# Tail of the expert stage: the last expert's down projection reordered, its scaled PSUM evacuation shared between the scalar and vector engines

A Trainium2 kernel in raw Bass, reviewed for correctness before it was run.

## The reference

~~~python
import numpy as np
import jax
import jax.numpy as jnp
def _softmax(x, axis=-1):
    return jax.nn.softmax(x, axis=axis)
def _gelu(x):
    return jax.nn.gelu(x, approximate=True)
def _silu(x):
    return jax.nn.silu(x)
def _sigmoid(x):
    return jax.nn.sigmoid(x)
def _layernorm(x, axis=-1, eps=1e-05):
    m = jnp.mean(x, axis=axis, keepdims=True)
    v = jnp.var(x, axis=axis, keepdims=True)
    return (x - m) / jnp.sqrt(v + eps)
def _scatter_add(tgt, idx, src, axis=0):
    return tgt.at[idx].add(src)
def _segment_sum(src, seg, n):
    return jax.ops.segment_sum(src, seg, n)
kernel_name = 'mk_flamingo_gated_d1_seqx_r4_724227'
def setup_inputs(seed: int=0):
    np.random.seed(seed)
    _w = jnp.asarray
    def _rec_inputs():
        import jax
        import jax.numpy as jnp
        _rk = jax.random.key(seed)
        x = -0.000125 + 0.9999 * jax.random.normal(jax.random.fold_in(_rk, 1), (4, 512, 512), jnp.float32)
        _lenS = 512 - jax.random.randint(jax.random.fold_in(_rk, 7), (4,), 0, max(1, 512 // 4) + 1, jnp.int32)
        _lenS2 = 512 - jax.random.randint(jax.random.fold_in(_rk, 8), (4,), 0, max(1, 512 // 4) + 1, jnp.int32)
        itok_BxS_13_99985 = jax.random.randint(jax.random.fold_in(_rk, 11), (4, 512), 13, 99986, jnp.int32)
        _ctx_2048P = jax.random.normal(jax.random.fold_in(_rk, 12), (4, 16, 512), jnp.float32)
        _ctx_2048c = jax.random.dirichlet(jax.random.fold_in(_rk, 512), 0.3 * jnp.ones((16,), jnp.float32), (4, 512))
        _ctx_2048t = jnp.einsum('bsk,bkd->bsd', _ctx_2048c, _ctx_2048P)
        _ctx_2048t = _ctx_2048t * jax.lax.rsqrt(jnp.mean(jnp.square(_ctx_2048t)) + 1e-12) * 0.953939
        ctx_2048 = 6.82029e-06 + 0.0200006 * (_ctx_2048t + 0.3 * jax.random.normal(jax.random.fold_in(_rk, 612), (4, 512, 512), jnp.float32))
        _g = jax.random.normal(jax.random.fold_in(_rk, 9001), (2, 1), jnp.float32)
        _g = jnp.sign(_g) * jnp.maximum(jnp.abs(_g), 1.0) + (_g == 0) * 1.0
        g_xattn = _g[0]
        g_ffn = _g[1]
        return (x, itok_BxS_13_99985, ctx_2048, g_xattn, g_ffn)
    x, itok_BxS_13_99985, ctx_2048, g_xattn, g_ffn = _rec_inputs()
    def _L0_xattn_setup():
        import jax, jax.numpy as jnp
        import numpy as np
        B, S, D = (4, 1024, 512)
        E = 4
        F = 2048 // E
        VOCAB = 25000
        key = jax.random.key(seed)
        k1, k2, k3, k4, k5 = jax.random.split(key, 5)
        hidden_states = jax.random.normal(k1, (B, S, D), dtype=jnp.float32)
        token_ids = jax.random.randint(k2, (B, S), 0, VOCAB, dtype=jnp.int64)
        Wg = jax.random.normal(k3, (E, F, D), dtype=jnp.float32) * 0.02
        Wu = jax.random.normal(k4, (E, F, D), dtype=jnp.float32) * 0.02
        Wd = jax.random.normal(k5, (E, D, F), dtype=jnp.float32) * 0.02
        return {'hidden_states': hidden_states, 'token_ids': token_ids, 'Wg': Wg, 'Wu': Wu, 'Wd': Wd}
    _L0_xattn_all = _L0_xattn_setup()
    _L0_xattn_in = {k: v for k, v in _L0_xattn_all.items() if k in ()}
    del _L0_xattn_all
    def _L0_ffn_setup():
        import jax, jax.numpy as jnp
        import numpy as np
        E = 16
        K = 2
        D = 512
        I = 352
        CAP = 256
        VOCAB = 32320
        key = jax.random.key(seed)
        ks = jax.random.split(key, 11)
        B, S = (4, 256)
        sd = 1.0 / np.sqrt(D)
        si = 1.0 / np.sqrt(I)
        return {'x': jax.random.normal(ks[0], (B, S, D), jnp.float32), 'input_ids': jax.random.randint(ks[1], (B, S), 0, VOCAB, dtype=jnp.int64), 'gate_w': jax.random.normal(ks[2], (E, D), jnp.float32) * sd, 'gate_b': jax.random.normal(ks[3], (E,), jnp.float32) * 0.01, 'W1': jax.random.normal(ks[4], (E, I, D), jnp.float32) * sd, 'W3': jax.random.normal(ks[5], (E, I, D), jnp.float32) * sd, 'W2': jax.random.normal(ks[6], (E, D, I), jnp.float32) * si, 'Ws1': jax.random.normal(ks[7], (I, D), jnp.float32) * sd, 'Ws3': jax.random.normal(ks[8], (I, D), jnp.float32) * sd, 'Ws2': jax.random.normal(ks[9], (D, I), jnp.float32) * si}
    _L0_ffn_all = _L0_ffn_setup()
    _L0_ffn_in = {k: v for k, v in _L0_ffn_all.items() if k in ('input_ids', 'gate_w', 'gate_b', 'W1', 'W3', 'W2', 'Ws1', 'Ws3', 'Ws2')}
    del _L0_ffn_all
    return {'x': x, 'itok_BxS_13_99985': itok_BxS_13_99985, 'ctx_2048': ctx_2048, 'g_xattn': g_xattn, 'g_ffn': g_ffn, 'L0_ffn_input_ids': _L0_ffn_in['input_ids'], 'L0_ffn_gate_w': _L0_ffn_in['gate_w'], 'L0_ffn_gate_b': _L0_ffn_in['gate_b'], 'L0_ffn_W1': _L0_ffn_in['W1'], 'L0_ffn_W3': _L0_ffn_in['W3'], 'L0_ffn_W2': _L0_ffn_in['W2'], 'L0_ffn_Ws1': _L0_ffn_in['Ws1'], 'L0_ffn_Ws3': _L0_ffn_in['Ws3'], 'L0_ffn_Ws2': _L0_ffn_in['Ws2']}
def reference(x, itok_BxS_13_99985, ctx_2048, g_xattn, g_ffn, L0_ffn_input_ids, L0_ffn_gate_w, L0_ffn_gate_b, L0_ffn_W1, L0_ffn_W3, L0_ffn_W2, L0_ffn_Ws1, L0_ffn_Ws3, L0_ffn_Ws2):
    import jax
    import jax.numpy as jnp
    def _L0_xattn_ref(hidden_states, token_ids, Wg, Wu, Wd):
        import jax, jax.numpy as jnp
        import numpy as np
        B, S, D = (4, 1024, 512)
        E = 4
        F = 2048 // E
        VOCAB = 25000
        tokens_per_expert = VOCAB // E
        tid = jnp.clip(token_ids, 0, VOCAB - 1)
        expert_ids = jnp.minimum(tid // tokens_per_expert, E - 1)
        out = jnp.zeros_like(hidden_states)
        for e in range(E):
            g = jax.nn.silu(jnp.einsum('bsd,fd->bsf', hidden_states, Wg[e]))
            u = jnp.einsum('bsd,fd->bsf', hidden_states, Wu[e])
            y = jnp.einsum('bsf,df->bsd', g * u, Wd[e])
            out = jnp.where((expert_ids == e)[..., None], y, out)
        return out
    def _L0_ffn_ref(x, input_ids, gate_w, gate_b, W1, W3, W2, Ws1, Ws3, Ws2):
        import jax, jax.numpy as jnp
        import numpy as np
        E = 16
        K = 2
        D = 512
        I = 352
        CAP = 256
        VOCAB = 32320
        shape = x.shape
        xt = x.reshape(-1, D)
        T = xt.shape[0]
        logits = xt.astype(jnp.float32) @ gate_w.astype(jnp.float32).T
        scores = jnp.sqrt(jax.nn.softplus(logits))
        _, idx = jax.lax.top_k(scores + gate_b, K)
        w = jnp.take_along_axis(scores, idx, axis=1)
        w = w / jnp.sum(w, axis=1, keepdims=True)
        e = idx.reshape(-1)
        onehot = jax.nn.one_hot(e, E, dtype=jnp.int32)
        pos = jnp.sum(onehot * (jnp.cumsum(onehot, axis=0) - 1), axis=1)
        valid = pos < CAP
        posc = jnp.where(valid, pos, 0)
        x_pairs = jnp.repeat(xt, K, axis=0)
        x_pairs = jnp.where(valid[:, None], x_pairs, 0.0)
        buf = jnp.zeros((E, CAP, D), xt.dtype).at[e, posc].add(x_pairs)
        g = jnp.einsum('ecd,eid->eci', buf, W1).astype(jnp.float32)
        u = jnp.einsum('ecd,eid->eci', buf, W3).astype(jnp.float32)
        h = (jax.nn.silu(g) * u).astype(xt.dtype)
        out = jnp.einsum('eci,edi->ecd', h, W2)
        y_pairs = out[e, posc] * (w.reshape(-1) * valid)[:, None]
        y = y_pairs.reshape(T, K, D).sum(axis=1)
        gs = jax.nn.silu((xt @ Ws1.T).astype(jnp.float32))
        us = (xt @ Ws3.T).astype(jnp.float32)
        shared = (gs * us).astype(xt.dtype) @ Ws2.T
        return (y + shared).astype(x.dtype).reshape(shape)
    x = x + jnp.tanh(g_xattn[0]) * _L0_xattn_ref(_layernorm(x, axis=-1), itok_BxS_13_99985, ctx_2048, ctx_2048, ctx_2048)
    x = x + jnp.tanh(g_ffn[0]) * _L0_ffn_ref(_layernorm(x, axis=-1), L0_ffn_input_ids, L0_ffn_gate_w, L0_ffn_gate_b, L0_ffn_W1, L0_ffn_W3, L0_ffn_W2, L0_ffn_Ws1, L0_ffn_Ws3, L0_ffn_Ws2)
    return x
_drawn_inputs = setup_inputs
def setup_inputs(seed=0):
    import zlib
    import numpy as np
    out = dict(_drawn_inputs(seed))
    spreads = {}
    factors = {}
    for name, (base, spread) in spreads.items():
        noise = np.random.default_rng([zlib.crc32(name.encode()), seed]).standard_normal(out[name].shape)
        drawn = base * np.exp(spread * noise) if base else spread * noise
        out[name] = jnp.asarray(drawn.astype(out[name].dtype))
    for name, factor in factors.items():
        out[name] = (out[name] * factor).astype(out[name].dtype)
    return out
~~~

## The kernel before

This version passed the check below.

Parts that the change does not touch are left out, as marked.

~~~python
import numpy as np
import concourse.bass as bass
from concourse import mybir
from contextlib import ExitStack
F32 = mybir.dt.float32
F32R = mybir.dt.float32r
BF16 = mybir.dt.bfloat16
I32 = mybir.dt.int32
ALU = mybir.AluOpType
ACT = mybir.ActivationFunctionType
AX = mybir.AxisListType
P = 128
TOK, D = 2048, 512
KD = D // P
NJ = TOK // P
E1, VOCAB1 = 4, 25000
NT = NJ + E1 - 1
E2, CAP = 16, 256
I_MLP = 352
NI = 3
IP = NI * P
LOG0 = I_MLP - 2 * P
TB = 4
NB = NJ // TB
BT = TB * P
NA = CAP // P
NQ = E2 * NA
EPS = 1e-5
PAD = TOK
C_TRI, C_LOW, C_ONE, C_IOTA = 0, P, 2 * P, 3 * P
C_TOKP, C_TOKJ = 4 * P, 4 * P + NJ
C_ID = C_TOKJ + NJ
C_KEEP = C_ID + P
C_EM = C_KEEP + E2 * NJ
C_SPARE = C_EM + E2
C_RANK = C_SPARE + NQ
C_END = C_RANK + NJ
# ... lines 38 to 51 left out
def gated_layer(nc, x, ids, ctx_t, gates, w13, w2, gate_b, const, out):
    stack = ExitStack()
    with stack:
        def sb(name, shape, dt=F32):
            return stack.enter_context(nc.sbuf_tensor(name, shape, dt))
        def sem(name):
            return stack.enter_context(nc.semaphore(name))
        halves_of_out = out.rearrange("t (h d) -> (t h) d", h=2)
        padded = nc.dram_tensor("padded", (NT * P, D), F32).ap()
        logit_rows = nc.dram_tensor("logit_rows", (TOK, E2), F32).ap()
        PC = KD * IP
        assert PC == NI * D
        SW = 3 * PC
        CX = E1 * KD * D
        slot0 = sb("slot0", [P, 2 * SW], F32R)
        arena = sb("arena", [P, 2 * CX + 4 * KD * P], F32R)
        SLOT = [(slot0[:, 0:SW], slot0[:, SW:2 * SW]),
# ... lines 69 to 73 left out
        BLK = 2 * KD * BT
# ... lines 75 to 109 left out
        idx2 = sb("idx2", [P, NQ, 2], I32)
        w_slot = sb("w_slot", [P, NQ])
        cur = sb("cur", [P, 8], I32)
        front = sb("front", [P, 4, D])
        xa, h = front[:, 0:2, :], front[:, 2:4, :]
        xb = sb("xb", [P, 2, D])
        s_sb = sb("s_sb", [P, NI * CAP])
        gu = sb("gu", [P, NI * CAP])
        xh_sb = sb("xh_sb", [P, 2, 2 * D])
        stats = sb("stats", [P, 2, 6])
# ... lines 120 to 127 left out
        y2 = [xh_sb[:, n // 2, (n % 2) * D:(n % 2 + 1) * D] for n in range(4)]
        y3 = [ys, xb]
        onehot1 = big_all[:, 0:NJ * P // 2].bitcast(BF16).rearrange("p (b n) -> p b n", n=P)
        onehot = [front[:, 2 * k:2 * k + 2, :].rearrange("p a d -> p (a d)").bitcast(BF16)
# ... lines 132 to 136 left out
        def bank(name):
            return stack.enter_context(nc.psum_tensor(name, [P, 512], F32))
        psT = [bank(f"psT{n}") for n in range(2)]
        psG = [bank(f"psG{n}") for n in range(4)]
        psY = [bank(f"psY{n}") for n in range(2)]
        def row_bank(j):
            return (psG[1], psG[2], psG[3], psY[1])[j][:, :] if j < TB else psT[j % 2][:, :]
        def row_tile(j):
            return ht[:, j % 4, :] if j % 8 < 4 else front[:, j % 4, :]
        def chunk_bank(n, m):
            return psG[2 * ((n + 1) % 2) + m][:, :]
# ... lines 148 to 151 left out
        w_hi = [sem(f"w_hi{c}") for c in range(3)]
        w_lo = [sem(f"w_lo{c}") for c in range(3)]
        ctx_here = [sem(f"ctx_here{n}") for n in range(E1)]
        ctx_hi_done, ctx_lo_done = sem("ctx_hi_done"), sem("ctx_lo_done")
# ... lines 156 to 158 left out
        chain = sem("chain")
        r1_tot, r1_pre, r1_hot, r1_src, r1_idx = (sem(f"r1_{n}") for n in ("tot", "pre", "hot", "src", "idx"))
        r2_tot, r2_pre, r2_hot, r2_src, r2_idx = (sem(f"r2_{n}") for n in ("tot", "pre", "hot", "src", "idx"))
        r2_whot, r2_wsrc, r2_w = (sem(f"r2_{n}") for n in ("whot", "wsrc", "w"))
        rank_hot, rank_src, rank_idx, rows_idx = (sem(n) for n in ("rank_hot", "rank_src", "rank_idx", "rows_idx"))
        padded_sent = [sem(f"padded_sent{n}") for n in range(2)]
        xa_here = [sem(f"xa_here{n}") for n in range(4)]
        xb_here = [sem(f"xb_here{n}") for n in range(2)]
        xh_sent = [sem(f"xh_sent{n}") for n in range(2)]
        stats_done, mv_done, newton, norm_ready = (sem(n) for n in ("stats_done", "mv_done", "newton", "norm_ready"))
        h_ready, hT_ps, hT_hi, hT_lo = (sem(n) for n in ("h_ready", "hT_ps", "hT_hi", "hT_lo"))
        p_ps, s_ready, gu_ready = (sem(n) for n in ("p_ps", "s_ready", "gu_ready"))
        gT_ps, gT_hi, gT_lo = (sem(n) for n in ("gT_ps", "gT_hi", "gT_lo"))
        half_hi = sem("half_hi")
        y_ps, x1_ready, xh_ready = sem("y_ps"), sem("x1_ready"), sem("xh_ready")
        ht_here = [sem(f"ht_here{n}") for n in range(8)]
        logits_sent, logits_here = sem("logits_sent"), sem("logits_here")
        bT_ps, bT_hi, bT_lo = sem("bT_ps"), sem("bT_hi"), sem("bT_lo")
        gate_ps, up_ps, silu_ready, hid_ready, hid_hi, hid_lo = (
            sem(n) for n in ("gate_ps", "up_ps", "silu_ready", "hid_ready", "hid_hi", "hid_lo"))
        log_copied, log_ps, log_ready = sem("log_copied"), sem("log_ps"), sem("log_ready")
        y2_ps, y2_copied = sem("y2_ps"), sem("y2_copied")
        y2_sent = [sem(f"y2_sent{n}") for n in range(4)]
        soft_in, soft = sem("soft_in"), sem("soft")
        g_here = [sem(f"g_here{n}") for n in range(4)]
        g_ps, g_hi, g_lo = sem("g_ps"), sem("g_hi"), sem("g_lo")
        up3_ps, silu3, hid3, hid3_hi, hid3_lo = (sem(n) for n in ("up3_ps", "silu3", "hid3", "hid3_hi", "hid3_lo"))
        y3_ps, y3_ready = sem("y3_ps"), sem("y3_ready")
        added = [sem(f"added{n}") for n in range(2)]
        block = stack.enter_context(nc.Block())
        def as_f32(ap):
            return ap.bitcast(F32)
        def landed(q, par):
            return 8 * q + 8 * (2 - par)
        def chunks(ap):
            return ap.rearrange("p (k t) -> p k t", k=KD)
        FIRST, LAST = -2, NT + 2
        SPLIT, ROWS0 = 8, 12
        def all_landed(eng, sent, q):
            for t in (q - 1, q):
                eng.wait_ge(sent[t % 2], landed(t, t % 2))
        def xa_of(t, par, known):
            return ys[:, par, :] if known in (0, 1) else xa[:, par, :]
        def xa_landed(eng, t, par, known):
            if known is not None and known < 2:
                eng.wait_ge(xa_here[known + 2], 16)
            else:
                eng.wait_ge(xa_here[par], landed(t, par))
        def stage1(eng, step):
            for t in range(FIRST, LAST):
                step(t, t % 2, t)
        def have(known, k):
            return known is None or 0 <= known + k < NT
        def had(known, k):
            return known is None or (known > FIRST and 0 <= known - 1 + k < NT)
# ... lines 214 to 221 left out
        def ctx_raw(e):
            if e < 2:
                return raw_flat[:, e * KD * D:(e + 1) * KD * D]
            return (ht if e == 2 else xh_sb)[:, :, :].rearrange("p a d -> p (a d)")
        def piece(ap, c):
            return ap[:, c * PC:(c + 1) * PC]
        @block.sync
        def _(sp):
            def load(s, c, known=True):
                if not (known and isinstance(s, int) and s == 0):
                    sp.wait_ge(w_lo[c], s)
                src = (w13[bass.ds(s, 1), :, c, :] if c < 2 else w2[bass.ds(s, 1), :, :])
                sp.dma_start(raw[:, c, :], src.rearrange("a p n -> (a p) n")).then_inc(raw_here[c], 16)
            sp.dma_start(cst[:, 0:C_ID], const[:, 0:C_ID]).then_inc(in_const, 16)
# ... lines 236 to 239 left out
            sp.wait_ge(zeroed, 1)
            for a, b in ((a, b) for a in range(NA) for b in range(2)):
                sp.dma_start(out[TOK + a * P:TOK + (a + 1) * P, b * D:(b + 1) * D], zeros[:, :]).then_inc(spare_sent, 16)
            sp.wait_ge(ctx_lo_done, E1)
# ... lines 244 to 263 left out
            load(E2, 2)
            for a in range(NA):
                sp.wait_ge(added[a], 16 * E2)
        @block.gpsimd
        def _(pool):
# ... lines 269 to 276 left out
            def gather_xa(t):
                if 4 <= t < 6:
                    pool.wait_ge(h_ready, t - 3)
                elif t >= 6:
                    pool.wait_ge(h_ready, t - 1)
                buf = ys[:, t % 2, :] if t in (2, 3) else xa[:, t % 2, :]
                pool.indirect_dma_start(buf, None, x, rows_of(t, 0)).then_inc(xa_here[t if t < 4 else t % 2], 16)
            def gather_xb(t):
                if t >= 2:
# ... lines 286 to 323 left out
                if t == NT - 1:
                    for j in range(TB, 2 * TB):
                        rank_gather(j)
                if t == NT:
                    for j in range(2 * TB, 3 * TB):
                        rank_gather(j)
            for j in range(3 * TB, NJ):
                rank_gather(j)
            for b in range(NB):
                send_logits(b)
            def send_y2(j):
                pool.wait_ge(y2_copied, j + 1)
                pool.indirect_dma_start(halves_of_out, ranked(1, j), y2[j % 4], None,
                                        compute_op=ALU.add).then_inc(y2_sent[j % 4], 16)
            for j in range(2 * TB):
                send_y2(j)
            def slots(q, col):
                return bass.IndirectOffsetOnAxis(ap=idx2[:, q, col:col + 1], axis=0)
            def gather(e):
                for a in range(NA):
                    n = 2 * (e % 2) + a
                    if e >= 2:
                        pool.wait_ge(g_ps, (e - 2) * NA + a + 1)
                    pool.indirect_dma_start(ht[:, n, :], None, halves_of_out, slots(e * NA + a, 0)).then_inc(g_here[n], 16)
            def add(e):
                for a in range(NA):
                    pool.wait_ge(y3_ready, e * NA + a + 1)
                    if e and a == 0:
                        for b in range(NA):
                            pool.wait_ge(added[b], e * 16)
                    pool.indirect_dma_start(halves_of_out, slots(e * NA + a, 1), y3[e % 2][:, a, :], None,
                                            compute_op=ALU.add).then_inc(added[a], 16)
            pool.wait_ge(r2_idx, 1)
            gather(0)
            gather(1)
            for j in range(2 * TB, NJ):
                send_y2(j)
            pool.wait_ge(spare_sent, 32 * NA)
            for n in range(4):
                pool.wait_ge(y2_sent[n], 16 * NJ // 4)
            for e in range(2, 5):
                gather(e)
            for e in range(E2):
                add(e)
                if e + 5 < E2:
                    gather(e + 5)
        @block.scalar
        def _(act):
            act.dma_start(tok_i[:, :], ids).then_inc(in_ids, 16)
            act.dma_start(gate_in[:, :], gates).then_inc(in_gates, 16)
            act.wait_ge(in_gates, 16)
            act.activation(tg[:, :], gate_in[:, :], ACT.Tanh).then_inc(tg_ready, 1)
            act.wait_ge(in_const, 16)
            act.activation(digits[:, :], iota, ACT.Copy).then_inc(digits_ready, 1)
            act.activation(s_sb[:, D:D + 2], gate_in[:, :], ACT.Silu)
            for e in range(E1):
                act.wait_ge(ctx_here[e], 16)
                act.activation(ctx_hi[:, e * KD * D:(e + 1) * KD * D], ctx_raw(e), ACT.Copy).then_inc(ctx_hi_done, 1)
            def norm(dst, src, col, done):
                act.activation(dst, src, ACT.Identity, scale=nwt[:, 3, col:col + 1],
                               bias=nwt[:, 4, col:col + 1]).then_inc(done, 1)
            def step(t, par, known):
                if have(known, -1):
                    act.wait_ge(gT_ps, t)
                    act.activation(gT[0], psT[1][:, :], ACT.Copy).then_inc(gT_hi, 1)
                if known == NT:
                    silu(0)
# ... lines 391 to 401 left out
                if have(known, 1):
                    act.wait_ge(hT_ps, t + 2)
                    act.activation(hT[0], psT[0][:, :], ACT.Copy).then_inc(hT_hi, 1)
                act.wait_ge(norm_ready, t + 3)
                if have(known, 2):
                    if had(known, 1):
                        act.wait_ge(hT_ps, t + 1)
                    norm(h[:, par, :], xa_of(t, par, known), 1 if known == 0 else 0, h_ready)
                if have(known, -2):
                    norm(xh_sb[:, par, D:2 * D], xh_sb[:, par, 0:D], 1, xh_ready)
                if SPLIT <= known < SPLIT + 4:
                    split_half(known - SPLIT)
                if ROWS0 <= known < ROWS0 + TB:
                    transposed(known - ROWS0)
            def split_half(n):
                c, s = n // 2, slice(n % 2 * (PC // 2), (n % 2 + 1) * (PC // 2))
                act.wait_ge(raw_here[c], 16)
                act.activation(piece(SLOT[0][0], c)[:, s], raw[:, c, s],
                               ACT.Copy).then_inc(w_hi[c] if n % 2 else half_hi, 1)
            def split(s, c, r):
                act.wait_ge(raw_here[c], 16 * s + 16)
                act.activation(piece(SLOT[r][0], c), raw[:, c, :], ACT.Copy).then_inc(w_hi[c], 1)
            def transposed(j):
                act.wait_ge(bT_ps, j + 1)
                act.activation(bl[j // TB][0][:, :, (j % TB) * P:(j % TB + 1) * P], chunks(row_bank(j)),
                               ACT.Copy).then_inc(bT_hi, 1)
            def silu(n):
                b, c = SEQ[n]
                act.wait_ge(gate_ps, n + 1)
                if n:
                    act.wait_ge(hid_ready, n)
                else:
                    act.wait_ge(gu_ready, NT)
                act.activation(s_sb[:, 0:BT], chunk_bank(n, 0), ACT.Silu).then_inc(silu_ready, 1)
            def copy_logits(n):
                b, c = SEQ[n]
                if b:
                    act.wait_ge(log_ps, b)
                else:
                    act.wait_ge(spare_sent, 32 * NA)
                act.activation(log_sb[:, :], chunk_bank(n, 0), ACT.Copy).then_inc(log_copied, 1)
            def high(n):
                b, c = SEQ[n]
# ... lines 445 to 447 left out
                if c < 2 and b >= 2:
                    act.wait_ge(y2_ps, TB * (b - 1))
                act.activation(hidden_of(b, c, 0), gu[:, 0:BT], ACT.Copy).then_inc(hid_hi, 1)
            def hidden(n):
                silu(n)
                high(n)
            def rows(j):
# ... lines 455 to 458 left out
                if j >= 4:
                    act.wait_ge(y2_sent[j % 4], 16 * (j // 4))
                act.activation(y2[j % 4], psY[j % 2][:, :], ACT.Copy, scale=tg[:, 1:2]).then_inc(y2_copied, 1)
            def router(n, dst, src, f, **kw):
                act.wait_ge(soft_in, n)
# ... lines 464 to 486 left out
            rows(3)
            hidden(7)
            silu(8)
            for j in range(TB, 2 * TB):
                rows(j)
            high(8)
            hidden(9)
            silu(10)
            act.wait_ge(up_ps, N_OF[2, 1] + 1)
            split(1, 0, 1)
            split(1, 1, 1)
            rows(2 * TB)
            rows(2 * TB + 1)
            high(10)
            rows(2 * TB + 2)
            hidden(11)
            def gathered(e):
                for a in range(NA):
                    act.wait_ge(g_ps, e * NA + a + 1)
                    act.activation(gl[0][:, :, a * P:(a + 1) * P], chunks(psT[a][:, :]), ACT.Copy).then_inc(g_hi, 1)
            def rows3(e, par, known):
                if known == 0:
                    act.wait_ge(r2_w, 1)
                for a in range(NA):
                    act.wait_ge(y3_ps, e * NA + a + 1)
                    if known is None or known >= 2:
                        act.wait_ge(added[a], e * 16 - 16)
                    act.activation(y3[par][:, a, :], psY[a][:, :], ACT.Copy,
                                   scale=w_slot[:, bass.ds(e * NA + a, 1)]).then_inc(y3_ready, 1)
            def step(e, r, known):
                more = known is None or known + 1 < E2
                def silu(c):
                    act.wait_ge(up3_ps, e * NI + c + 1)
                    if known != 0 and c == 0:
                        act.wait_ge(hid3, e * NI)
                    act.activation(s_sb[:, c * CAP:(c + 1) * CAP], psG[c][:, 0:CAP], ACT.Silu).then_inc(silu3, 1)
                def high(c):
                    act.wait_ge(hid3, e * NI + c + 1)
                    if known != 0 and c == 0:
                        act.wait_ge(y3_ps, e * NA - NA)
                    act.activation(hid[:, r, 0, c * CAP:(c + 1) * CAP], gu[:, c * CAP:(c + 1) * CAP],
                                   ACT.Copy).then_inc(hid3_hi, 1)
                if more:
                    split(e + 2, 1, r)
                silu(0)
                if known != 0:
                    act.wait_ge(y3_ps, e * NA - NA)
                split(e + 1, 2, 1 - r)
                high(0)
                silu(1)
                high(1)
                if known == E2 - 1:
                    rows3(e - 1, 1 - r, known - 1)
                silu(2)
                if more:
# ... lines 542 to 545 left out
                if known is None or 0 < known < E2 - 1:
                    rows3(e - 1, 1 - r, None if known is None else known - 1)
            gathered(0)
            for j in range(TB * (NB - 1) - 1, NJ):
# ... lines 550 to 554 left out
        def _(dve):
            links = [0]
            def link(ins):
                links[0] += 1
                ins.then_inc(chain, 1)
                dve.wait_ge(chain, links[0])
            def S(n, w=1):
# ... lines 562 to 568 left out
            def low_ctx(e):
                dve.wait_ge(ctx_hi_done, e + 1)
                c = slice(e * KD * D, (e + 1) * KD * D)
                dve.tensor_tensor(ctx_lo[:, c], ctx_raw(e), as_f32(ctx_hi[:, c]), ALU.subtract).then_inc(ctx_lo_done, 1)
            dve.memset(S(12)[:, 0:1], 0.0)
# ... lines 574 to 587 left out
            dve.wait_ge(r1_pre, 1)
            link(dve.tensor_tensor(S(17, E1).rearrange("p (e j) -> p e j", e=E1), run, over(psY[0][:, 0:E1], NJ), ALU.add))
            link(dve.tensor_tensor(S(21, E1), S(17, E1), S(4, E1), ALU.mult))
            link(dve.tensor_reduce(S(25), S(21, E1).rearrange("p (e j) -> p j e", e=E1), AX.X, ALU.add))
# ... lines 592 to 621 left out
            NEWTON = 11
            def step(t, par, known):
                one, two = have(known, 2) and known != 0, have(known, -2)
                if two:
                    dve.wait_ge(y_ps, t - 1)
                    dve.wait_ge(xb_here[par], landed(t - 2, par))
                    if known is None or known >= 4:
                        dve.wait_ge(xh_sent[par], landed(t - 4, par))
                        dve.wait_ge(padded_sent[par], landed(t - 4, par))
                    dve.scalar_tensor_tensor(xh_sb[:, par, 0:D], psY[0][:, :], tg[:, 0:1], xb[:, par, :],
                                             ALU.mult, ALU.add).then_inc(x1_ready, 1)
# ... lines 633 to 666 left out
                if one or two:
# ... lines 668 to 676 left out
                    n = [0]
                    def nw(ins):
                        n[0] += 1
                        ins.then_inc(newton, 1)
                        dve.wait_ge(newton, base + n[0])
                    V, Y, T, R, B = (nwt[:, m, cs] for m in range(5))
# ... lines 683 to 696 left out
                    assert n[0] == NEWTON
                    dve.scalar_tensor_tensor(B, mv[:, cs, 0], -1.0, R, ALU.mult, ALU.mult).then_inc(norm_ready, 2 if pair else 1)
                if pair:
                    low_ctx(3)
# ... lines 701 to 718 left out
            def split_half(n):
# ... lines 720 to 726 left out
                if n % 2:
                    i.then_inc(w_lo[c], 1)
            def rank_digits(n):
                tile = q_rank[:, :, 2 * NJ:3 * NJ]
# ... lines 731 to 752 left out
            def split(s, c, r):
                dve.wait_ge(w_hi[c], s + 1)
                dve.tensor_tensor(piece(SLOT[r][1], c), raw[:, c, :], as_f32(piece(SLOT[r][0], c)),
                                  ALU.subtract).then_inc(w_lo[c], 1)
            def transposed(j):
                dve.wait_ge(bT_hi, j + 1)
# ... lines 759 to 798 left out
            B = [x_[:, :, :] for x_ in big]
            L = logits[:, :, :]
            dve.wait_ge(logits_here, 16)
            dve.scalar_tensor_tensor(B[0], L, -1.0, L, ALU.mult, ALU.max).then_inc(soft_in, 1)
            gate(6)
            dve.wait_ge(soft, 1)
# ... lines 805 to 847 left out
            link(dve.tensor_copy(S(12, 4), SI(2, 4)))
            link(dve.tensor_scalar(S(16, 2), S(8, 2), float(CAP), 1024.0, ALU.is_gt, ALU.mult))
            link(dve.tensor_tensor(S(14, 2), S(14, 2), S(16, 2), ALU.add))
            qn = [along(iota[:, 0:NQ], NJ), [over(S(14 + k), NQ) for k in range(2)]]
# ... lines 852 to 860 left out
            U = [S(n, 2) for n in (16, 18, 20, 22)]
# ... lines 862 to 892 left out
            def gathered(e):
                for a in range(NA):
                    dve.wait_ge(g_hi, e * NA + a + 1)
                    s = slice(a * P, (a + 1) * P)
                    dve.tensor_tensor(gl[1][:, :, s], chunks(psT[a][:, :]), as_f32(gl[0][:, :, s]),
                                      ALU.subtract).then_inc(g_lo, 1)
            def step(e, r, known):
                more = known is None or known + 1 < E2
                def gate(c):
                    s = slice(c * CAP, (c + 1) * CAP)
                    dve.wait_ge(silu3, e * NI + c + 1)
                    if known != 0 and c == 0:
                        dve.wait_ge(hid3_lo, e * NI)
                    dve.tensor_tensor(gu[:, s], s_sb[:, s], psG[c][:, CAP:2 * CAP], ALU.mult).then_inc(hid3, 1)
                def low(c):
                    s = slice(c * CAP, (c + 1) * CAP)
                    dve.wait_ge(hid3_hi, e * NI + c + 1)
                    dve.tensor_tensor(hid[:, r, 1, s], gu[:, s], as_f32(hid[:, r, 0, s]), ALU.subtract).then_inc(hid3_lo, 1)
                if more:
                    split(e + 2, 1, r)
                gate(0)
                split(e + 1, 2, 1 - r)
                low(0)
                gate(1)
                low(1)
                gate(2)
                if more:
                    gathered(e + 1)
                low(2)
                if known is None or known + 3 <= E2:
                    split(e + 3, 0, 1 - r)
                if known == 0:
                    dve.wait_ge(r2_wsrc, 1)
                    link(dve.tensor_copy(U[0], psG[3][:, 0:NQ]))
                    link(dve.tensor_tensor(U[1], psG[3][:, NQ:2 * NQ], U[0], ALU.add))
                    dve.tensor_tensor(w_slot[:, :], psG[3][:, 2 * NQ:3 * NQ], U[1], ALU.add).then_inc(r2_w, 1)
            hidden(11)
            gathered(0)
            weigh(0)
            weigh(1)
            split(2, 0, 0)
            stage3(dve, step)
        @block.tensor
        def _(pe):
            def product(ps, left, right, n, total):
                for m, (a, b) in enumerate(((0, 0), (0, 1), (1, 0))):
                    ins = pe.matmul(ps, left[a], right[b], start=n == 0 and m == 0, stop=n == total - 1 and m == 2)
                return ins
            def transpose4(ps, src):
                for k in range(KD):
                    ins = pe.transpose(ps[:, k * P:(k + 1) * P], src[:, k * P:(k + 1) * P], ident)
                return ins
            pe.wait_ge(in_const, 16)
            pe.wait_ge(r1_tot, 1)
            pe.matmul(psY[0][:, 0:E1], tri, S12(small)[:, 1:E1 + 1], start=True, stop=False)
            pe.matmul(psY[0][:, 0:E1], low_tri, S12(small)[:, 0:E1], start=False, stop=True)
            pe.matmul(psY[0][:, E1:2 * E1], ones, S12(small)[:, 0:E1], start=True, stop=True).then_inc(r1_pre, 1)
            pe.wait_ge(r1_hot, 1)
            for j in range(NJ):
                ins = pe.matmul(psY[1][:, 0:2 * NT], onehot1[:, j, :], q_tok[0][:, j, 0:2 * NT], start=j == 0, stop=j == NJ - 1)
            ins.then_inc(r1_src, 1)
            pe.wait_ge(in_rest, 16)
            pe.wait_ge(tile_ready, 1)
            pe.nop(nofuse=True)
            def weights(t):
                return pe.value_load(tile_e[0:1, bass.ds(t, 1)], min_val=0, max_val=E1 - 1)
            def ctx(w, k):
                return [c[:, bass.ds(w * (KD * D) + k * D, D)] for c in (ctx_hi, ctx_lo)]
            def transposed(j):
                pe.wait_ge(ht_here[j % 8], 16 * (j // 8 + 1))
# ... lines 963 to 966 left out
                transpose4(row_bank(j), row_tile(j)).then_inc(bT_ps, 1)
            def step(t, par, known):
                if have(known, 0):
                    w = weights(t)
# ... lines 971 to 976 left out
                if have(known, 0):
                    pe.wait_ge(hT_lo, t + 1)
                    for k in range(KD):
                        s = slice(k * P, (k + 1) * P)
                        ins = product(psG[0][:, :], [hT[0][:, s], hT[1][:, s]], ctx(w, k), k, KD)
                    ins.then_inc(p_ps, 1)
                if have(known, 1):
                    pe.wait_ge(h_ready, t + 2)
                    transpose4(psT[0], h[:, (par + 1) % 2, :]).then_inc(hT_ps, 1)
                if ROWS0 <= known < ROWS0 + TB:
                    transposed(known - ROWS0)
                if known == NT - 1:
                    half_up(0, 0)
                if have(known, -1):
# ... lines 991 to 994 left out
                    for k in range(KD):
                        s = slice(k * P, (k + 1) * P)
                        ins = product(psY[0][:, :], [gT[0][:, s], gT[1][:, s]], ctx(v, k), k, KD)
                    ins.then_inc(y_ps, 1)
                if known == 6:
                    pe.wait_ge(rank_hot, 1)
                    for j in range(NJ):
                        ins = pe.matmul(psY[1][:, 4 * NJ:6 * NJ], onehot1[:, j, :], q_rank[:, j, 0:2 * NJ],
                                        start=j == 0, stop=j == NJ - 1)
                    ins.then_inc(rank_src, 1)
            def half_up(n, m):
                b, c = SEQ[n]
                if m == 0:
# ... lines 1008 to 1012 left out
                    elif n == 1:
                        pe.wait_ge(gu_ready, NT)
                pe.wait_ge(w_lo[m], 1)
                for k in range(KD):
                    o = k * IP + c * P
                    left = [piece(s, m)[:, o:o + P] for s in SLOT[0]]
                    ins = product(chunk_bank(n, m), left, [part[:, k, :] for part in bl[b]], k, KD)
                ins.then_inc((gate_ps, up_ps)[m], 1)
            def up(n):
                half_up(n, 0)
                half_up(n, 1)
            def logits_of(b):
# ... lines 1025 to 1027 left out
                for j in range(TB):
                    s = slice(j * P, (j + 1) * P)
                    t = pe.transpose(psY[1][:, s], log_sb[:, s], ident)
                t.then_inc(log_ps, 1)
            def down(j):
# ... lines 1033 to 1035 left out
                if j % TB == 0:
                    pe.wait_ge(hid_lo, N_OF[b, 1] + 1)
                    pe.wait_ge(w_lo[2], 1)
                if j == 1:
                    pe.wait_ge(log_ready, NB)
                if j >= 2:
                    pe.wait_ge(y2_copied, j - 1)
                for c in range(NI):
                    s = slice((j % TB) * P, (j % TB + 1) * P)
                    left = [hidden_of(b, c, m)[:, s] for m in range(2)]
                    right = [piece(s, 2)[:, c * D:(c + 1) * D] for s in SLOT[0]]
                    ins = product(psY[j % 2][:, :], left, right, c, NI)
                ins.then_inc(y2_ps, 1)
            def to_slots(k, ps, q, ready, n):
                pe.wait_ge(ready, k + 1)
                for j in range(NJ):
                    ins = pe.matmul(ps[:, 0:n], onehot[k][:, j, :], q[k][:, j, :],
                                    start=k == 0 and j == 0, stop=k == 1 and j == NJ - 1)
                return ins
            stage1(pe, step)
            for n in range(1, NB):
# ... lines 1057 to 1080 left out
            to_slots(0, psT[1], q_tok, r2_hot, 2 * NQ)
            up(10)
            to_slots(1, psT[1], q_tok, r2_hot, 2 * NQ).then_inc(r2_src, 1)
            for j in range(2 * TB, 3 * TB - 1):
                down(j)
            up(11)
            def gathered(e, r, first):
                for a in range(NA):
                    n = 2 * r + a
                    pe.wait_ge(g_here[n], landed(e, r))
                    if not first:
                        pe.wait_ge(g_lo, (e - 1) * NA + a + 1)
                    transpose4(psT[a], ht[:, n, :]).then_inc(g_ps, 1)
            def down3(e, r, first):
                pe.wait_ge(hid3_lo, (e + 1) * NI)
                pe.wait_ge(w_lo[2], e + 2)
                for a in range(NA):
                    if not first:
                        pe.wait_ge(y3_ready, (e - 1) * NA + a + 1)
                    for c in range(NI):
                        o = c * CAP + a * P
                        left = [hid[:, 1 - r, m, o:o + P] for m in range(2)]
                        right = [piece(s, 2)[:, c * D:(c + 1) * D] for s in SLOT[r]]
                        ins = product(psY[a][:, :], left, right, c, NI)
                    ins.then_inc(y3_ps, 1)
            def last_down3():
                e, r = E2 - 1, 1 - (E2 - 1) % 2
                for c0, c1 in ((0, NI - 1), (NI - 1, NI)):
                    pe.wait_ge(hid3_lo, e * NI + c1)
                    pe.wait_ge(w_lo[2], e + 2)
                    for a in range(NA):
                        pe.wait_ge(y3_ready, (e - 1) * NA + a + 1)
                        for c in range(c0, c1):
                            o = c * CAP + a * P
                            left = [hid[:, 1 - r, m, o:o + P] for m in range(2)]
                            right = [piece(s, 2)[:, c * D:(c + 1) * D] for s in SLOT[r]]
                            ins = product(psY[a][:, :], left, right, c, NI)
                        if c1 == NI:
                            ins.then_inc(y3_ps, 1)
            def step(e, r, known):
                pe.wait_ge(g_lo, (e + 1) * NA)
                for m in range(2):
                    pe.wait_ge(w_lo[m], e + 2)
                for c in range(NI):
                    if known == E2 - 1 and c == NI - 1:
                        down3(e - 1, r, False)
                    if known != 0:
                        pe.wait_ge(hid3, (e - 1) * NI + c + 1)
                    for m in range(2):
                        for k in range(KD):
                            o = k * IP + c * P
                            left = [piece(s, m)[:, o:o + P] for s in SLOT[1 - r]]
                            ins = product(psG[c][:, m * CAP:(m + 1) * CAP], left,
                                          [part[:, k, :] for part in gl], k, KD)
                    ins.then_inc(up3_ps, 1)
                if known is None or known + 1 < E2:
                    gathered(e + 1, 1 - r, False)
                if known == 0:
                    to_slots(0, psG[3], q_w, r2_whot, 3 * NQ)
                    to_slots(1, psG[3], q_w, r2_whot, 3 * NQ).then_inc(r2_wsrc, 1)
                if known is None or 0 < known < E2 - 1:
                    down3(e - 1, r, known == 1)
            gathered(0, 0, True)
            for j in range(TB * (NB - 1) - 1, NJ):
                down(j)
            stage3(pe, step)
            last_down3()
SEQ = [(0, 2), (0, 0), (1, 2), (2, 2), (3, 2), (0, 1)] + [(b, c) for b in range(1, NB) for c in range(2)]
N_OF = {bc: n for n, bc in enumerate(SEQ)}
def S12(small):
    return small[:, 12 * NJ:13 * NJ]
def kernel(**inputs):
# ... lines 1153 to 1160 left out
    def down(w):
        e = w.shape[0]
        t = np.zeros((e, IP, D), w.dtype)
        t[:, :I_MLP, :] = w.transpose(0, 2, 1)
        return t.reshape(e, NI, P, D).transpose(0, 2, 1, 3).reshape(e, P, NI * D)
    w1 = side(np.concatenate([f["L0_ffn_Ws1"][None], f["L0_ffn_W1"]]))
    w3 = side(np.concatenate([f["L0_ffn_Ws3"][None], f["L0_ffn_W3"]]))
# ... lines 1168 to 1180 left out
    args = [nc.dram_tensor(k, v.shape, mybir.dt.from_np(v.dtype), kind="ExternalInput").ap() for k, v in arrays.items()]
    args.append(nc.dram_tensor("out", (TOK + CAP, 2 * D), F32, kind="ExternalOutput").ap())
# ... lines 1183 to 1186 left out
~~~

## The change

The change shortens the end of the kernel, after the last expert's hidden block is ready. The tensor engine orders the last six products so that row block 0 finishes while row block 1 still has work left. Evacuation of each finished `psY[a]` with the slot weight is then split by columns: the scalar engine takes the first 256 and the vector engine the last 256. A new semaphore, `y3_half`, makes the accumulating scatter wait for both halves.

~~~diff
--- before.py
+++ after.py
@@ -182,9 +182,9 @@
         soft_in, soft = sem("soft_in"), sem("soft")
         g_here = [sem(f"g_here{n}") for n in range(4)]
         g_ps, g_hi, g_lo = sem("g_ps"), sem("g_hi"), sem("g_lo")
         up3_ps, silu3, hid3, hid3_hi, hid3_lo = (sem(n) for n in ("up3_ps", "silu3", "hid3", "hid3_hi", "hid3_lo"))
-        y3_ps, y3_ready = sem("y3_ps"), sem("y3_ready")
+        y3_ps, y3_ready, y3_half = sem("y3_ps"), sem("y3_ready"), sem("y3_half")
         added = [sem(f"added{n}") for n in range(2)]
         block = stack.enter_context(nc.Block())
         def as_f32(ap):
             return ap.bitcast(F32)
@@ -347,8 +347,10 @@
                     pool.indirect_dma_start(ht[:, n, :], None, halves_of_out, slots(e * NA + a, 0)).then_inc(g_here[n], 16)
             def add(e):
                 for a in range(NA):
                     pool.wait_ge(y3_ready, e * NA + a + 1)
+                    if e == E2 - 1:
+                        pool.wait_ge(y3_half, a + 1)
                     if e and a == 0:
                         for b in range(NA):
                             pool.wait_ge(added[b], e * 16)
                     pool.indirect_dma_start(halves_of_out, slots(e * NA + a, 1), y3[e % 2][:, a, :], None,
@@ -510,9 +512,10 @@
                 for a in range(NA):
                     act.wait_ge(y3_ps, e * NA + a + 1)
                     if known is None or known >= 2:
                         act.wait_ge(added[a], e * 16 - 16)
-                    act.activation(y3[par][:, a, :], psY[a][:, :], ACT.Copy,
+                    cols = slice(0, D // 2) if known == E2 - 1 else slice(0, D)
+                    act.activation(y3[par][:, a, cols], psY[a][:, cols], ACT.Copy,
                                    scale=w_slot[:, bass.ds(e * NA + a, 1)]).then_inc(y3_ready, 1)
             def step(e, r, known):
                 more = known is None or known + 1 < E2
                 def silu(c):
@@ -931,8 +934,15 @@
             weigh(0)
             weigh(1)
             split(2, 0, 0)
             stage3(dve, step)
+            e = E2 - 1
+            dve.wait_ge(added[0], e * 16 - 16)
+            dve.wait_ge(added[1], e * 16 - 16)
+            for a in range(NA):
+                dve.wait_ge(y3_ps, e * NA + a + 1)
+                dve.tensor_scalar(y3[e % 2][:, a, D // 2:D], psY[a][:, D // 2:D], w_slot[:, e * NA + a:e * NA + a + 1], None,
+                                  ALU.mult).then_inc(y3_half, 1)
         @block.tensor
         def _(pe):
             def product(ps, left, right, n, total):
                 for m, (a, b) in enumerate(((0, 0), (0, 1), (1, 0))):
@@ -1104,20 +1114,19 @@
                         ins = product(psY[a][:, :], left, right, c, NI)
                     ins.then_inc(y3_ps, 1)
             def last_down3():
                 e, r = E2 - 1, 1 - (E2 - 1) % 2
-                for c0, c1 in ((0, NI - 1), (NI - 1, NI)):
-                    pe.wait_ge(hid3_lo, e * NI + c1)
-                    pe.wait_ge(w_lo[2], e + 2)
-                    for a in range(NA):
+                pe.wait_ge(w_lo[2], e + 2)
+                for a, c in ((0, 0), (0, 1), (1, 0), (0, 2), (1, 1), (1, 2)):
+                    pe.wait_ge(hid3_lo, e * NI + max(c + 1, NI - 1))
+                    if c == 0:
                         pe.wait_ge(y3_ready, (e - 1) * NA + a + 1)
-                        for c in range(c0, c1):
-                            o = c * CAP + a * P
-                            left = [hid[:, 1 - r, m, o:o + P] for m in range(2)]
-                            right = [piece(s, 2)[:, c * D:(c + 1) * D] for s in SLOT[r]]
-                            ins = product(psY[a][:, :], left, right, c, NI)
-                        if c1 == NI:
-                            ins.then_inc(y3_ps, 1)
+                    o = c * CAP + a * P
+                    left = [hid[:, 1 - r, m, o:o + P] for m in range(2)]
+                    right = [piece(s, 2)[:, c * D:(c + 1) * D] for s in SLOT[r]]
+                    ins = product(psY[a][:, :], left, right, c, NI)
+                    if c == NI - 1:
+                        ins.then_inc(y3_ps, 1)
             def step(e, r, known):
                 pe.wait_ge(g_lo, (e + 1) * NA)
                 for m in range(2):
                     pe.wait_ge(w_lo[m], e + 2)
~~~

## The check

The check is the build for the chip, then a run in the instruction-level simulator with its race detector on. The run must end, and the outputs must be finite and agree with the reference within bounds. The ways it can end:

A. it passes
B. a data race: two accesses to the same memory (SBUF, PSUM or DRAM) that nothing orders, a PSUM bank conflict among them
C. a semaphore race: a wait that different increments can meet, or an increment or clear that is not ordered with a wait and can change what the wait sees
D. deadlock or hang: instructions wait on each other for ever, whether the build finds the cycle, the simulator stops, or the run times out
E. NaN or inf turns up in an output or on the way
F. wrong values: finite, but they differ from the reference by more than the check allows
G. a read of memory that was never written or still holds another tile's data, or an access out of bounds
H. the build refuses the kernel: no space, an operand or instruction that the hardware rules do not allow, or a check of the builder such as low-precision accumulation
I. the chip stops the program with an error

## The review, before the run

**PSUM banks `psY[0]` and `psY[1]` (least trust).** Each is `[P, 512]` fp32, which is 2 KiB per partition and exactly one bank.
- For the last expert, ACT runs `act.wait_ge(y3_ps, e * NA + a + 1)` and reads `psY[a][:, 0:256]`. DVE runs `dve.wait_ge(y3_ps, e * NA + a + 1)` and reads `psY[a][:, D // 2:D]`.
- Both waits are for 31 when `a` is 0 and 32 when `a` is 1, so the same matmul increment releases both engines.
- DVE never waits for `y3_ready`, and ACT never waits for `y3_half`. Nothing orders the two reads.
- The columns are disjoint, but the bank and all 128 partitions are shared. The Trainium skill's PSUM page says two engines on one bank and quadrant collide, including ScalarE read against VectorE read at disjoint columns.
- DVE's last prior work is `low(2)`, which the tensor engine needs before it can finish, so DVE will probably be idle at the wait. ACT has little left by then too. The overlap is therefore the expected schedule.
- Elsewhere in the visible code, a bank read by both engines is handed over. `gate(c)` waits `silu3` before reading the other half of `psG[c]`, and `gathered` waits `g_hi` before rereading `psT[a]`. This is the first visible place with no handover. Giving ACT bank 0 and DVE bank 1 would avoid it.
- The open question is whether the detector counts two reads as a bank conflict.

**Accumulation groups: safe.** The order is (0,0), (0,1), (1,0), (0,2), (1,1), (1,2). Each bank sees c = 0, 1, 2 in order, with start at c = 0 and stop at c = 2. The interleaved groups lie in different banks. `y3_ps` rises to 31 for a = 0, then 32 for a = 1.

**Tensor engine waits: safe.** `hid3_lo` is awaited at 47 for c = 0 and 1, and at 48 for c = 2. DVE supplies 48 in total. `y3_ready` at 29 and 30 protects each bank from overwrite before expert 14 is evacuated. `w_lo[2]` at 17 is unchanged.

**Output buffer `y3[1]` (`xb`): safe.** Its previous reader is the scatter of expert 13. Both engines wait for `added` to reach 224, which is 14 × 16. Pool issues the expert 14 scatter only after both `added` counts reach 224, so later increments cannot satisfy that wait early.

**Scatter: safe.** Pool waits `y3_ready` at 31 or 32 and `y3_half` at 1 or 2. DVE alone increments `y3_half`, twice and in order. Both halves are written before the DMA reads the row.

**`w_slot` read on DVE: safe.** DVE wrote it in step 0 with `r2_w`. ACT waited for `r2_w`, then signalled `y3_ready`. PE waited for that before later products, and DVE waits for `y3_ps`. The same-engine read is ordered through that chain.

**Deadlock: none found.** DVE's new waits come after `stage3`. They need pool scatters up to expert 13 and the last matmuls, and neither depends on this new DVE work.

**Column choice on ACT.** The test is `known == E2 - 1`. The in-step call passes `known - 1` = 14 and keeps the full width. The final call is not shown and must pass 15. If it passed `None`, ACT would write all 512 columns and overlap DVE's write, which is also a race.

**Shapes and numerics: safe.** All operands are fp32, and the scalar is a `[P, 1]` column of `w_slot`. Multiplying on DVE matches the scaled copy well within any sensible bound. One extra semaphore is affordable. The one-operation `tensor_scalar` with `None` is the only small build risk.

Chances: A 33, B 58, C 2, D 2, E 0.5, F 1, G 0.5, H 2, I 1.

Forecast: B.

## The result

The version failed with a data race.

~~~text
PsumBankConflict: PSUM bank conflict (core 0): Activation READ(psY0) and the earlier DVE READ(psY0) both use PSUM bank 6, partitions 0-31, and nothing orders them: the earlier instruction is DVE instruction #769 and engine Activation is only synchronized with DVE instructions through #768. Two engines may not access one 2048-byte PSUM bank within the same 32-partition quadrant at the same time, reads included and whether or not their bytes overlap (here partitions 0-127 on DVE and 0-127 on Activation): the bank is one single-ported RAM per partition and the hardware does not arbitrate. On trn2 the NEFF runs to completion and NRT reports TRAINIUM_NC_ERROR_TYPE_PSUM_COLLISION (NRT_EXEC_COMPLETED_WITH_ERR, code 1004), a colliding read can return corrupted data and a colliding Activation or DVE write is mostly dropped; measured for every pairing of a PE write, an Activation read or write and a DVE read or write in one block, clean across quadrants and across banks. Order the two with a semaphore wait, or put them on different banks. (neuron-cc's scheduler fences such pairs, in a pass concourse does not run; Tile serializes the accesses to each PSUM bank.)
Prior Instruction I-3190 : DVE TensorScalarPtr wait:S[y3_ps]>=31 out=[dt.float32@xb_set+256:[[1024, 128], [1, 256]]] in=[dt.float32@psY0_set+256:[[512, 128], [1, 256]], dt.float32@w_slot_set+30:[[32, 128], [1, 1]]] op0=AluOpType.mult reverse0=False op1=AluOpType.bypass reverse1=False apply_transpose=False is_tensor_scalar_addr=False is_scalar_tensor_tensor=False is_tensor_tensor_scan=False negate_second_output=False  update:S[y3_half]++1
Current Instruction I-1631 : ACT Activation wait:S[added0]>=224 out=[dt.float32@xb_set:[[1024, 128], [1, 256]]] in=[dt.float32@psY0_set:[[512, 128], [1, 256]], 0, dt.float32@w_slot_set+30:[[32, 128], [1, 1]], 0] func=ActivationFunctionType.Copy  update:S[y3_ready]++1
~~~

## The repair

A later version passed the same check. Against the failing version:

~~~diff
--- before.py
+++ after.py
@@ -177,19 +177,19 @@
         gate_ps, up_ps, silu_ready, hid_ready, hid_hi, hid_lo = (
             sem(n) for n in ("gate_ps", "up_ps", "silu_ready", "hid_ready", "hid_hi", "hid_lo"))
         log_copied, log_ps, log_ready = sem("log_copied"), sem("log_ps"), sem("log_ready")
         y2_ps, y2_copied = sem("y2_ps"), sem("y2_copied")
         y2_sent = [sem(f"y2_sent{n}") for n in range(4)]
         soft_in, soft = sem("soft_in"), sem("soft")
         g_here = [sem(f"g_here{n}") for n in range(4)]
         g_ps, g_hi, g_lo = sem("g_ps"), sem("g_hi"), sem("g_lo")
         up3_ps, silu3, hid3, hid3_hi, hid3_lo = (sem(n) for n in ("up3_ps", "silu3", "hid3", "hid3_hi", "hid3_lo"))
-        y3_ps, y3_ready, y3_half = sem("y3_ps"), sem("y3_ready"), sem("y3_half")
+        y3_ps, y3_ready = sem("y3_ps"), sem("y3_ready")
         added = [sem(f"added{n}") for n in range(2)]
         block = stack.enter_context(nc.Block())
         def as_f32(ap):
             return ap.bitcast(F32)
         def landed(q, par):
             return 8 * q + 8 * (2 - par)
         def chunks(ap):
             return ap.rearrange("p (k t) -> p k t", k=KD)
         FIRST, LAST = -2, NT + 2
@@ -342,20 +342,18 @@
             def gather(e):
                 for a in range(NA):
                     n = 2 * (e % 2) + a
                     if e >= 2:
                         pool.wait_ge(g_ps, (e - 2) * NA + a + 1)
                     pool.indirect_dma_start(ht[:, n, :], None, halves_of_out, slots(e * NA + a, 0)).then_inc(g_here[n], 16)
             def add(e):
                 for a in range(NA):
                     pool.wait_ge(y3_ready, e * NA + a + 1)
-                    if e == E2 - 1:
-                        pool.wait_ge(y3_half, a + 1)
                     if e and a == 0:
                         for b in range(NA):
                             pool.wait_ge(added[b], e * 16)
                     pool.indirect_dma_start(halves_of_out, slots(e * NA + a, 1), y3[e % 2][:, a, :], None,
                                             compute_op=ALU.add).then_inc(added[a], 16)
             pool.wait_ge(r2_idx, 1)
             gather(0)
             gather(1)
             for j in range(2 * TB, NJ):
@@ -507,20 +505,19 @@
                     act.wait_ge(g_ps, e * NA + a + 1)
                     act.activation(gl[0][:, :, a * P:(a + 1) * P], chunks(psT[a][:, :]), ACT.Copy).then_inc(g_hi, 1)
             def rows3(e, par, known):
                 if known == 0:
                     act.wait_ge(r2_w, 1)
                 for a in range(NA):
                     act.wait_ge(y3_ps, e * NA + a + 1)
                     if known is None or known >= 2:
                         act.wait_ge(added[a], e * 16 - 16)
-                    cols = slice(0, D // 2) if known == E2 - 1 else slice(0, D)
-                    act.activation(y3[par][:, a, cols], psY[a][:, cols], ACT.Copy,
+                    act.activation(y3[par][:, a, :], psY[a][:, :], ACT.Copy,
                                    scale=w_slot[:, bass.ds(e * NA + a, 1)]).then_inc(y3_ready, 1)
             def step(e, r, known):
                 more = known is None or known + 1 < E2
                 def silu(c):
                     act.wait_ge(up3_ps, e * NI + c + 1)
                     if known != 0 and c == 0:
                         act.wait_ge(hid3, e * NI)
                     act.activation(s_sb[:, c * CAP:(c + 1) * CAP], psG[c][:, 0:CAP], ACT.Silu).then_inc(silu3, 1)
                 def high(c):
@@ -929,25 +926,18 @@
                     link(dve.tensor_copy(U[0], psG[3][:, 0:NQ]))
                     link(dve.tensor_tensor(U[1], psG[3][:, NQ:2 * NQ], U[0], ALU.add))
                     dve.tensor_tensor(w_slot[:, :], psG[3][:, 2 * NQ:3 * NQ], U[1], ALU.add).then_inc(r2_w, 1)
             hidden(11)
             gathered(0)
             weigh(0)
             weigh(1)
             split(2, 0, 0)
             stage3(dve, step)
-            e = E2 - 1
-            dve.wait_ge(added[0], e * 16 - 16)
-            dve.wait_ge(added[1], e * 16 - 16)
-            for a in range(NA):
-                dve.wait_ge(y3_ps, e * NA + a + 1)
-                dve.tensor_scalar(y3[e % 2][:, a, D // 2:D], psY[a][:, D // 2:D], w_slot[:, e * NA + a:e * NA + a + 1], None,
-                                  ALU.mult).then_inc(y3_half, 1)
         @block.tensor
         def _(pe):
             def product(ps, left, right, n, total):
                 for m, (a, b) in enumerate(((0, 0), (0, 1), (1, 0))):
                     ins = pe.matmul(ps, left[a], right[b], start=n == 0 and m == 0, stop=n == total - 1 and m == 2)
                 return ins
             def transpose4(ps, src):
                 for k in range(KD):
                     ins = pe.transpose(ps[:, k * P:(k + 1) * P], src[:, k * P:(k + 1) * P], ident)
~~~

## Which parts matter

Each of these was run through the same check:

- only the part of the repair at lines 351 to 352 (from `if e == E2 - 1:`) of the failing version: failed with a data race, as before
- only the part of the repair at lines 516 to 517 (from `cols = slice(0, D // 2) if known == E2 - 1 else slice(0, D)`) of the failing version: failed with a data race, as before
- only the part of the repair at lines 938 to 944 (from `e = E2 - 1`) of the failing version: deadlocked ("DeadlockException: Deadlock detected! / simulate(): machine quiescent with 5 timeline(s) still parked — deadlock: /   core 0 I-159: parked on SemWait { wait: SyncWait { sync_type: semaphore, id: 216, ant_name: Some("added0"), wait_mode: sem_ge_imm, wait_value: Some(256), wait_reg: None }, receive_overhead_ns: 0 }")
- the repair without its part at lines 186 to 186 (from `y3_ps, y3_ready, y3_half = sem("y3_ps"), sem("y3_ready"), sem("y3_half`) of the failing version: passed the check
- the repair without its part at lines 516 to 517 (from `cols = slice(0, D // 2) if known == E2 - 1 else slice(0, D)`) of the failing version: gave wrong values ("output 0 (4, 512, 512): relative error 7.811e-02 (under 2e-2 is asked for); farthest at (1, 393, 275): 0.11130368709564209 for 1.8658274412155151")

## Why

The fault is two readers of one PSUM bank with nothing between them. `psY[a]` is declared as `[P, 512]` fp32, one full 2 KiB bank on all 128 partitions. For the last expert the change splits its evacuation by columns:

- ACT, in `rows3`, waits `act.wait_ge(y3_ps, e * NA + a + 1)` and reads `psY[a][:, cols]`, the first 256 columns.
- DVE, after `stage3(dve, step)`, waits `dve.wait_ge(y3_ps, e * NA + a + 1)` and reads `psY[a][:, D // 2:D]`.

The numbers in the message fix the trip. With e = 15 and a = 0, the `y3_ps` wait is 15·2 + 0 + 1 = 31, the `w_slot` column is 30 and the `added` wait is 15·16 − 16 = 224. The DVE instruction shows `wait:S[y3_ps]>=31` and `w_slot_set+30`. The ACT instruction shows `wait:S[added0]>=224` and `w_slot_set+30`.

In `last_down3` the product (0, 2), fourth of six, raises `y3_ps` to 31. That releases both engines. DVE's read came first, as #769.

ACT's knowledge of DVE comes through the tensor engine, whose product waited for `hid3_lo`. In the code, `low(2)` is the last DVE work before the new block, which fits "only synchronized with DVE instructions through #768". ACT waits for nothing that DVE signals after its read, and DVE does not wait for `y3_ready`. The new `y3_half` orders only the Pool scatter. Disjoint columns do not help, because the conflict is per bank and quadrant. The same pattern stands for `psY[1]` at 32, but the run stopped at `psY0`.

The repair removes the DVE block, so ACT is again the only reader. This is a cure and not a silencing: the second access no longer exists. The price is the shared evacuation.

The part runs show which edits belong together:

- Removing only the Pool wait, or restoring only ACT's full width, leaves DVE's read in place. Both failed with a data race, as before.
- Removing only the DVE block deadlocked. `add(15)` has `pool.wait_ge(y3_half, a + 1)` ahead of its scatter in Pool's stream, and nothing now increments `y3_half`. The scatter that would bring `added[0]` from 240 to 256 is never issued. The last wait on the sync engine, `sp.wait_ge(added[a], 16 * E2)`, is for 256, which matches the parked wait shown.
- The repair with ACT's half-width slice kept gave wrong values. Only columns 0 to 255 of `y3[1]` are rewritten. By the code, the rest still holds expert 13's rows and is scattered with expert 15's. The farthest error, at column 275, lies in that half.
- The repair with the `y3_half` declaration kept passed, so that line is irrelevant.

So the DVE block's removal takes away the race, and the other two edits undo what depended on it. The reordered loop in `last_down3` survives in the passing version and has nothing to do with the fault.

The evidence does not settle how much time a shared evacuation would save. Two ways to keep DVE at work would be ACT on bank 0 and DVE on bank 1, or making DVE wait `y3_ready` at `e * NA + a + 1` before its half. Both are not run, and the first would also need new Pool waits.

## On a chip

Where the two reads overlap, it would do harm on a chip. The Trainium skill's PSUM page reports that a ScalarE read overlapping a VectorE read in one bank and quadrant, disjoint columns included, raised `PSUM_COLLISION` with status 1004 on 20 of 20 executes whose access streams were made to overlap, and that colliding readers mostly get wrong data. How far these two short reads would overlap on silicon was not measured here.

## The review in hindsight

The review chose B and named the bank, the two engines and the missing order. The deciding step was "so the same matmul increment releases both engines", followed by checking that neither engine waits for the other's signal. Its comparison with `gate(c)` and `gathered`, where the bank is handed over, showed what was missing.

One real flaw is the weight of 33 on A, resting on "The open question is whether the detector counts two reads as a bank conflict". The PSUM page it had just cited includes reads against reads, and the check is described as reporting unordered accesses. The passage on which engine would be idle was not needed for the forecast, since a missing order does not depend on timing; it bears on how likely the reads are to overlap on a chip.

Its condition that the final `rows3` call "must pass 15" is borne out by the message: ACT's instruction at `w_slot_set+30` covers 256 columns.

## What to carry to other kernels

When the evacuation of a PSUM tile is split between ScalarE and VectorE, check that the two shares lie in different banks or 32-partition quadrants, or that a semaphore orders the two engines; disjoint columns of one bank can still collide, reads included. A shared wait on the producing matmul releases both readers and orders neither against the other. When such a split is taken out, remove the consumer's extra wait and the narrowed slice with it: here one leftover deadlocked and the other gave stale columns.
